# A change to a kernel

A Trainium2 kernel in raw Bass. Each change is traced through the code before it is run; then its result is given, and at the end why.

## The inputs

From the reference program:

~~~python
kernel_name = 'mk_vit_tower_d2_tok_img1024_r4_d8ce14'
~~~

The reference program's inputs, by name, type and shape:

~~~text
x: float32 [16, 3, 96, 96]
L0_tok_W_lin: float32 [256, 768]
L0_tok_b_lin: float32 [256]
L0_tok_class_token: float32 [1, 1, 256]
L0_tok_position_embeddings: float32 [1, 37, 256]
L0_attn_w_q: float32 [256, 1024]
L0_attn_w_k: float32 [256, 1024]
L0_attn_w_v: float32 [256, 1024]
L0_attn_w_o: float32 [1024, 256]
L0_attn_rel_bias_table: float32 [32, 16]
L0_ffn_router_w: float32 [7, 256]
L0_ffn_w_gate: float32 [7, 256, 1024]
L0_ffn_w_up: float32 [7, 256, 1024]
L0_ffn_w_down: float32 [7, 1024, 256]
L0_ffn_sw_gate: float32 [1, 256, 1024]
L0_ffn_sw_up: float32 [1, 256, 1024]
L0_ffn_sw_down: float32 [1, 1024, 256]
L1_attn_W_delta: float32 [256, 256]
L1_attn_b_delta: float32 [256]
L1_attn_W_value: float32 [256, 256]
L1_attn_b_value: float32 [256]
L1_ffn_W_r: float32 [256, 256]
L1_ffn_W_k: float32 [256, 256]
L1_ffn_W_v: float32 [256, 256]
L1_ffn_mu_r: float32 [256]
L1_ffn_mu_k: float32 [256]
~~~

## The kernel

This version passes the check below. Parts that the changes do not touch are left out, as marked.

~~~python
import math
from contextlib import ExitStack
import numpy as np
import concourse.bass as bass
from concourse import mybir
F32 = mybir.dt.float32
F32R = mybir.dt.float32r
ACT = mybir.ActivationFunctionType
ALU = mybir.AluOpType
AX = mybir.AxisListType
P = 128
B = 16
# ... lines 13 to 15 left out
T = NP + 1
N = B * T
# ... lines 18 to 21 left out
HEADS = 16
DH = 64
INNER = HEADS * DH
HP = INNER // P
# ... lines 26 to 28 left out
HID = 1024
# ... lines 30 to 32 left out
C = 2
NC = N // C
# ... lines 35 to 38 left out
VG = 5
NT = 640
TT = NT // P
TA = NC // P
T2 = 2 * T
RT = 64
QR = RT + T
VR = T2 + T
SC = 8 * T2
# ... lines 48 to 50 left out
W1 = KD * HID
BUCKETS = 32
EPS = 1e-5
MC = [(0, 0), (1, 0), (0, 1), (1, 1)]
PB_POS, PB_CLS, PB_BLIN, PB_BD, PB_BV, PB_MUR, PB_MUK, PB_WR = 0, 74, 76, 78, 80, 82, 84, 86
PB = PB_WR + KD * E
CB_OH, CB_ID, CB_TRI = 0, 100, 100 + P
# ... lines 58 to 66 left out
BACK = KH * C - FRONT
# ... lines 68 to 71 left out
def pat(a, off, *dims):
    return bass.AP(a.tensor, a.offset + off, [list(a.ap[0])] + [list(d) for d in dims])
def vit_tower(nc, blocks, par, const, table, w_q, w_k, w_v, w_o, w_gate, w_up, w_down, w_l1, out):
    ctx = ExitStack()
    with ctx:
        def sb(name, cols, dt=F32):
            return ctx.enter_context(nc.sbuf_tensor(name, [P, cols], dt))
        def sem(name):
            return ctx.enter_context(nc.semaphore(name))
        ws = sb("w_stage", 3 * W1)
        vreg = sb("v_region", PAIRS * INNER)
        hT = sb("hT", KD * N)
        xnf = sb("xn_f32", KD * NT)
        xc = sb("x_centred", KD * N)
        sq = sb("x_squared", KD * N)
        rstd = sb("rstd", N)
        eps = sb("eps", 1)
        qb = sb("q_buf", 2 * NT)
        kb = sb("k_buf", 2 * N)
# ... lines 91 to 97 stand in the diff
        ones = sb("ones_over_d", P)
        zero = sb("zeros", P)
        blank = sb("blank_rows", 2 * D)
        small = sb("small", 24)
        wh = sb("w_hi", 3 * W1, F32R)
        wl = sb("w_lo", 3 * W1, F32R)
        cr = sb("c_region", 2 * HP * N, F32R)
        xs = sb("xn_split", 2 * KD * NT, F32R)
        xh, xl = xs[:, 0:KD * NT], xs[:, KD * NT:2 * KD * NT]
        ps = ctx.enter_context(nc.psum_tensor("ps", [P, 8, 512], F32))
# ... lines 108 to 110 left out
        PW = KF * NPC * C
# ... lines 112 to 117 left out
        def patch_at(k, c):
            return slice((k * C + c) * NPC, (k * C + c + 1) * NPC)
        patch_h, patch_l = cr[:, 0:PW], cr[:, PW:2 * PW]
        v_all = vreg[:, :]
# ... lines 122 to 125 left out
        V_ROWS = (VR, VR, P, 3 * T + T - 2 * GIVEN, P)
# ... lines 127 to 129 left out
        def v_half(g, n):
            if V_PAIR[g] is None:
                return sq[0:V_ROWS[g], n * 512:(n + 1) * 512]
            o = V_PAIR[g] * INNER + n * 512
            return v_all[0:V_ROWS[g], o:o + 512]
        def v_tokens(g, k):
# ... lines 136 to 138 left out
            return (x[:, k * NT + V_FIRST[g] * T:k * NT + V_FIRST[g] * T + r] for x in (xh, xl))
        def v_rows_of(pair, r0, n):
            return v_all[r0:r0 + n, pair * INNER:(pair + 1) * INNER]
        ctx_h, ctx_l = cr[:, 0:HP * N], cr[:, HP * N:2 * HP * N]
# ... lines 143 to 186 left out
        ident = cb[:, CB_ID:CB_ID + P]
# ... lines 188 to 194 left out
        s = {n: sem(n) for n in (
# ... lines 196 to 199 left out
            "pt_mm pt_ev ctx_mm ctx_hi ctx_lo wo_mm "
# ... lines 201 to 208 left out
        d_late = [sem(f"d_late{i}") for i in range(C)]
        d_vm = [sem(f"d_vm{i}") for i in range(C)]
        d_w = [sem(f"d_w{i}") for i in range(3)]
        w_hi = [sem(f"w_hi{i}") for i in range(3)]
# ... lines 213 to 220 left out
        def bank(k, cols=512, off=0):
            return ps[:, k, off:off + cols]
# ... lines 223 to 230 left out
        def piece(a, n, rows=KH):
            if n == "dn":
                return a[:, 2 * W1:2 * W1 + rows * D]
            return pat(a[:], (n[0] == "u") * W1 + int(n[1]) * (HID // 2), [HID, KD], [1, HID // 2])
        def tokens(t):
            return min(P, N - t * P)
        def columns(a, p, h):
            return pat(a[:], p * W1 + h * (INNER // 2), [INNER, KD], [1, INNER // 2])
        def unit(u):
            return (u // KH, u % KH) if u < KH else (1, u - KH + KH * C - FRONT if u < FRONT else u - FRONT)
# ... lines 241 to 251 stand in the diff
            return 4 if n == 1 else 6
        def var_bank(L, c):
            if L == 1:
                return bank(6, NC, P * c)
            return bank((4 if L != 2 else 5) + 2 * c, NC)
        def mean_bank(L, c):
            if L == 2:
                return bank(4 + 2 * c, NC)
            if (L, c) == (0, 1):
                return bank(7, NC)
            return bank(6, NC, P) if L == 1 and c == 1 else bank(2 * c, NC)
        STEPS = [(L, c) for L in range(4) for c in range(C)]
# ... lines 264 to 271 left out
        def _(sp):
# ... lines 273 to 276 left out
            for i in range(C):
                r = slice(KF * FB + i * KF // C * NPC, KF * FB + (i + 1) * KF // C * NPC)
# ... lines 279 to 281 left out
            def gather_tokens(g, *pieces):
                at = 0
                for o, n in pieces:
                    sp.dma_start(pat(xv, 2 * KD * P * (g - 3) + at, [P, 2 * KD], [1, n]).bitcast(F32),
                                 pat(xs[:], o, [NT, 2 * KD], [1, n]).bitcast(F32)).then_inc(s["d_xv"], 16)
                    at += n
            def part(p):
                return ws[:, p * W1:(p + 1) * W1]
# ... lines 290 to 299 left out
            sp.wait_ge(s["gap_set"], 1)
# ... lines 301 to 307 left out
            sp.dma_start(part(2).rearrange("p (k n) -> p k n", k=HP), rows(w_o, HP)).then_inc(d_w[2], 16)
            def evicted(g):
                sp.wait_ge(s["v_ev_act"], g + 1)
                sp.wait_ge(s["v_ev_dve"], g + 1)
            def move(c, pair, to, rows):
                sp.dma_start(v_all[to:to + rows.shape[0], pair * INNER:(pair + 1) * INNER], rows).then_inc(d_vm[c], 16)
# ... lines 314 to 325 left out
            sp.wait_ge(s["gap_set"], 4)
# ... lines 327 to 358 left out
            sp.wait_ge(s["sc_ev"], 5)
            load("g0", 0)
            sp.wait_ge(s["sc_ev"], 6)
            fill_rows(1)
            sp.wait_ge(w_lo[1], 1)
            sp.wait_ge(s["sc_ev"], 7)
            load("u0", 0)
            sp.wait_ge(s["sc_ev"], 8)
            fill_rows(2)
            sp.wait_ge(s["sc_ev"], 9)
            load("g1", 0)
            sp.wait_ge(s["sc_ev"], 10)
            fill_rows(3)
            sp.wait_ge(s["sc_ev"], 11)
            load("u1", 0)
            sp.wait_ge(w_lo[2], 2)
            for i in range(2):
                sp.wait_ge(s["sc_ev"], 12 + 2 * i)
# ... lines 377 to 379 left out
            sp.wait_ge(s["sc_ev"], 15)
# ... lines 381 to 402 left out
            sp.dma_start(ws[:, 2 * W1 + KH // 2 * D:2 * W1 + KH // 2 * D + KD * D],
# ... lines 404 to 410 left out
            send(0, 1, 1)
            sp.wait_ge(s["out_ok"], 1)
            send(1, KD, 1)
            sp.wait_ge(s["d_out"], 16 * 3)
        @block.gpsimd
        def _(pool):
            g = nc.gpsimd
            g.memset(zero[:], 0.0).then_inc(s["const_set"], 1)
            g.memset(ones[:], 1.0 / D).then_inc(s["const_set"], 1)
            g.memset(eps[:], EPS).then_inc(s["const_set"], 1)
# ... lines 421 to 427 stand in the diff
            def half_low(n, e):
                pool.wait_ge(hi_e[n], e + 1)
                for k in range(KD):
                    o = W1 + k * HID + int(n[1]) * (HID // 2)
                    r = slice(o, o + HID // 2)
                    w = g.tensor_tensor(wl[:, r], ws[:, r], wh[:, r].bitcast(F32), ALU.subtract)
                w.then_inc(lo_e[n], 1)
            def down_low(e, rows=KH):
                pool.wait_ge(hi_e["dn"], e + 1)
                for k in range(0, rows, 2):
                    r = slice(2 * W1 + k * D, 2 * W1 + (k + 2) * D)
                    w = g.tensor_tensor(wl[:, r], ws[:, r], wh[:, r].bitcast(F32), ALU.subtract)
                w.then_inc(lo_e["dn"], 1)
            for p in (2, 1, 0):
                h = 0 if p == 2 else 1
                pool.wait_ge(w_hi[p], 2)
                if p == 1:
                    pool.wait_ge(s["ln_lo"], 2)
                for k in range(KD):
                    o = p * W1 + k * INNER + h * (INNER // 2)
# ... lines 448 to 470 stand in the diff
            for k in range(KD):
                if k == 1:
                    pool.wait_ge(s["gate_mul"], 1)
                r = slice(W1 + k * HID + HID // 2, W1 + (k + 1) * HID)
                w = g.tensor_tensor(wl[:, r], ws[:, r], wh[:, r].bitcast(F32), ALU.subtract)
            w.then_inc(lo_e["u1"], 1)
            pool.wait_ge(s["d_zero"], 80)
            for t in range(TT):
                pool.wait_ge(s["rows_set"], 1 if t < TA else 2)
                pool.wait_ge(s["xt_ok"], (1, 1, 2, 2, 3)[t])
# ... lines 481 to 505 left out
            with pool.Else():
                def dense_expert(e):
                    def weigh(u):
                        pool.wait_ge(s["gate_mul"], e * 16 + (u + 1 - BACK))
                        pool.wait_ge(s["hid_lo"], e * 16 + (u - 1 - BACK))
                        g.tensor_tensor(wprod_b[:, (u % 2) * NC:(u % 2 + 1) * NC],
                                        prod_b[:, (u % 2) * NC:(u % 2 + 1) * NC],
                                        cbe[:, (u // 8) * NC:(u // 8 + 1) * NC], ALU.mult).then_inc(s["weighted"], 1)
                    def low(u):
                        pool.wait_ge(s["hid_hi"], e * 16 + (u + 1 - BACK))
                        g.tensor_tensor(hid_l[:, (u % 4) * NC:(u % 4 + 1) * NC],
                                        wprod_b[:, (u % 2) * NC:(u % 2 + 1) * NC],
                                        hid_h[:, (u % 4) * NC:(u % 4 + 1) * NC].bitcast(F32),
                                        ALU.subtract).then_inc(s["hid_lo"], 1)
# ... lines 520 to 540 left out
            for c in range(C):
                for m in range(KD):
                    pool.wait_ge(s["ln_xn"], 8 + 2 * c + m)
                    g.tensor_scalar(pat(tmp[4], m * N + c * NC, [T, BC], [1, T]),
                                    pat(xnf[:], m * XW + c * BC * (T + 1), [T + 1, BC], [1, T]),
                                    small[:, 4 + m:5 + m], None, ALU.mult).then_inc(s["mixr_mul"], 1)
            for i, (m, c) in enumerate(MC[:3]):
                r = slice(m * N + c * NC, m * N + (c + 1) * NC)
                pool.wait_ge(s["gated"], i + 1)
                g.tensor_tensor(tmp[5][:, r], hT[:, r], tmp[2][:, r], ALU.add).then_inc(s["out0_ok"], 1)
        @block.scalar
        def _(act):
# ... lines 553 to 556 left out
            def output_high(i):
                r = slice(2 * W1 + i * W1 // 4, 2 * W1 + (i + 1) * W1 // 4)
                act.wait_ge(d_w[2], 32)
                a.activation(wh[:, r], ws[:, r], ACT.Copy).then_inc(w_hi[2], 1)
            def columns_high(p, h):
                act.wait_ge(d_w[p], 16)
                a.activation(columns(wh, p, h), columns(ws, p, h), ACT.Copy).then_inc(w_hi[p], 1)
            for k in range(FULL, KF):
                act.wait_ge(d_patch[k], 16)
                a.activation(wh[:, k * D:(k + 1) * D], wlin_s(k), ACT.Copy).then_inc(s["tok_hi"], 1)
                a.activation(patch_h[:, patch_at(k, 0)], patch_s(k, 0), ACT.Copy).then_inc(s["tok_hi"], 1)
            for k in range(FULL, KF):
                act.wait_ge(d_late[k // (KF // C)], 16)
                a.activation(patch_h[:, patch_at(k, 1)], patch_s(k, 1), ACT.Copy).then_inc(s["tok_hi"], 1)
# ... lines 571 to 580 left out
            def root(L, c):
                r = rstd[:, c * NC:(c + 1) * NC]
                act.wait_ge(s["ln_var"], 2 * L + c + 1)
                a.activation(r, var_bank(L, c), ACT.Ln, bias=eps[:, 0:1]).then_inc(s["ln_log"], 1)
                act.wait_ge(s["ln_log"], 2 * L + c + 1)
                a.activation(r, r, ACT.Exp, scale=-0.5).then_inc(s["ln_rs"], 1)
            def high(L, c):
                act.wait_ge(s["ln_xn"], 2 * L + c + 1)
                a.activation(chunk(xh[:], c, NT), chunk(xnf[:], c, NT), ACT.Copy).then_inc(s["ln_hi"], 1)
            def v_evac(g):
                act.wait_ge(s["v_mm"], 2 * g + 1)
                a.activation(v_half(g, 0), ps[0:V_ROWS[g], v_bank(g, 0), :], ACT.Copy).then_inc(s["v_ev_act"], 1)
# ... lines 593 to 602 left out
            v_evac(0)
# ... lines 604 to 606 left out
            v_evac(1)
            root(0, 1)
            high(0, 1)
            def q_evac(n):
                hp, c = n // 2, n % 2
                act.wait_ge(s["q_mm"], n + 1)
                if hp >= 2:
                    act.wait_ge(s["sc_mm"], 2 * hp - 2)
                a.activation(qb[:, (hp % 2) * NT + c * NC:(hp % 2) * NT + (c + 1) * NC], bank(qk_bank(n), NC),
                             ACT.Copy).then_inc(s["q_ev"], 1)
            def k_evac(n):
                hp, c = n // 2, n % 2
                act.wait_ge(s["k_mm"], n + 1)
                if hp >= 2:
                    act.wait_ge(s["sc_mm"], 2 * hp - 2)
                a.activation(kb[:, (hp % 2) * N + c * NC:(hp % 2) * N + (c + 1) * NC], bank(qk_bank(n) + 1, NC),
                             ACT.Copy).then_inc(s["k_ev"], 1)
# ... lines 624 to 654 stand in the diff
            def shared_down_high(i, done):
                h = slice(2 * W1 + i * W1 // 2, 2 * W1 + (i + 1) * W1 // 2)
                act.wait_ge(d_e["dn"], 32)
                a.activation(wh[:, h], ws[:, h], ACT.Copy).then_inc(done, 1)
            for n in ("g0", "u0", "u1", "g1"):
                piece_high(n, 0)
            square(1, 0)
            root(1, 0)
            high(1, 0)
            preload(ACT.Silu, 7)
# ... lines 665 to 673 left out
            def shared_high(u):
# ... lines 675 to 677 left out
                a.activation(hid_h[:, (u % 4) * NC:(u % 4 + 1) * NC], prod_b[:, (u % 2) * NC:(u % 2 + 1) * NC],
                             ACT.Copy).then_inc(s["hid_hi"], 1)
            def tokens_copy(i):
                n0, n1, b, o = XT[i]
                act.wait_ge(s["xt_mm"], i + 1)
                a.activation(xt_f[:, n0 * P:n1 * P], bank(b, (n1 - n0) * P, o), ACT.Copy).then_inc(s["xt_ok"], 1)
# ... lines 684 to 703 left out
            def weight_exponentials():
                act.wait_ge(s["rt_shift"], 1)
                a.activation(ex, ex, ACT.Exp).then_inc(s["rt_exp"], 1)
            def rows_high(e):
                act.wait_ge(s["xg_mm"], e)
                a.activation(xg(e)[0], turned(e), ACT.Copy).then_inc(s["g_xh"], 1)
# ... lines 710 to 719 left out
            def back_high(i):
                act.wait_ge(s["b_mul"], i + 1)
                a.activation(bh_h[:, i * NC:(i + 1) * NC], prod_k[:, (i % 2) * NC:(i % 2 + 1) * NC],
                             ACT.Copy).then_inc(s["b_hi"], 1)
# ... lines 724 to 735 left out
            def dense_expert(e):
                def high(u):
                    act.wait_ge(s["weighted"], e * 16 + (u - 13))
                    act.wait_ge(s["dn_mm"], e * 16 + (u - 3 - BACK))
                    a.activation(hid_h[:, (u % 4) * NC:(u % 4 + 1) * NC], wprod_b[:, (u % 2) * NC:(u % 2 + 1) * NC],
                                 ACT.Copy).then_inc(s["hid_hi"], 1)
# ... lines 742 to 747 left out
            with act.If(act.value_load(count_i[0:1, 0:1]) <= HELD):
                def gathered_expert(e):
# ... lines 750 to 754 left out
                    def high(i):
                        act.wait_ge(s["g_mul"], x * 4 + (i + 1))
                        a.activation(gh_h[:, i * G:(i + 1) * G], prod_g[:, (i % 2) * G:(i % 2 + 1) * G],
                                     ACT.Copy).then_inc(s["g_hi"], 1)
# ... lines 759 to 791 left out
                    a.activation(y_s[0:SP, o:o + D], bank(4, D)[0:SP, :], ACT.Copy).then_inc(s["y_ok"], 1)
# ... lines 793 to 829 left out
            def delta(c, m):
# ... lines 831 to 833 left out
                a.activation(tmp[0][:, r], bank(4 + i, NC), ACT.Sigmoid,
                             bias=pb[:, PB_BD + m:PB_BD + m + 1]).then_inc(s["ra_sig"], 1)
                act.wait_ge(s["ra_sig"], 2 * i + 1)
                a.activation(tmp[2][:, r], tmp[0][:, r], ACT.Copy, scale=-1.0, bias=1.0).then_inc(s["ra_sig"], 1)
            def previous(c, m):
                act.wait_ge(s["ln_xn"], 8 + 2 * c + m)
                a.activation(pat(tmp[1], m * N + c * NC, [T, BC], [1, T]),
                             pat(xnf[:], m * XW + c * BC * (T + 1), [T + 1, BC], [1, T]),
                             ACT.Copy, scale=small[:, 6 + m:7 + m]).then_inc(s["mix_mul"], 1)
# ... lines 843 to 878 left out
        def _(dve):
# ... lines 880 to 885 left out
            def sub(o, x, hi):
                return v.tensor_tensor(o, x, hi.bitcast(F32), ALU.subtract)
            def columns_low(p, h, ready):
                dve.wait_ge(w_hi[p], ready)
                sub(columns(wl, p, h), columns(ws, p, h), columns(wh, p, h)).then_inc(w_lo[p], 1)
            def patch_low(k, c, split):
                dve.wait_ge(s["tok_hi"], split)
                sub(patch_l[:, patch_at(k, c)], patch_s(k, c), patch_h[:, patch_at(k, c)]).then_inc(s["tok_lo"], 1)
            SPLIT0 = 2 * (KF - FULL)
            for k in range(FULL, KF):
                r = slice(k * D, (k + 1) * D)
                dve.wait_ge(s["tok_hi"], 2 * (k - FULL) + 1)
                sub(wl[:, r], wlin_s(k), wh[:, r]).then_inc(s["tok_lo"], 1)
# ... lines 899 to 904 left out
            def embedded(i):
                m, c = MC[i]
                dve.wait_ge(s["tok_mm"], i + 1)
                v.scalar_tensor_tensor(out=pat(hT[:], m * N + c * NC + 1, [T, BC], [1, NP]),
# ... lines 909 to 911 left out
                                       op0=ALU.add, op1=ALU.add).then_inc(s["h_ready"], 1)
            def centre(L, c):
                dve.wait_ge(s["ln_mean"], 2 * L + c + 1)
                if (L, c) in FINE:
                    for m in range(KD):
                        v.tensor_tensor(rows_of(xc, c, m), rows_of(hT, c, m), mean_bank(L, c),
                                        ALU.subtract).then_inc(s["ln_xc"], 1)
                else:
                    v.tensor_tensor(chunk(xc[:], c), chunk(hT[:], c), pat(mean_bank(L, c), 0, [0, KD], [1, NC]),
                                    ALU.subtract).then_inc(s["ln_xc"], 1)
            def normal(L, c):
                dve.wait_ge(s["ln_rs"], 2 * L + c + 1)
                if (L, c) in FINE:
                    for m in range(KD):
                        v.tensor_tensor(xnf[:, m * NT + c * NC:m * NT + (c + 1) * NC], rows_of(xc, c, m),
                                        rstd[:, c * NC:(c + 1) * NC], ALU.mult).then_inc(s["ln_xn"], 1)
                else:
                    v.tensor_tensor(chunk(xnf[:], c, NT), chunk(xc[:], c), pat(rstd[:], c * NC, [0, KD], [1, NC]),
                                    ALU.mult).then_inc(s["ln_xn"], 1)
            def low(L, c):
                dve.wait_ge(s["ln_hi"], 2 * L + c + 1)
                sub(chunk(xl[:], c, NT), chunk(xnf[:], c, NT), chunk(xh[:], c, NT)).then_inc(s["ln_lo"], 1)
            def v_evac(g):
                dve.wait_ge(s["v_mm"], 2 * g + 2)
                v.tensor_copy(v_half(g, 1), ps[0:V_ROWS[g], v_bank(g, 1), :]).then_inc(s["v_ev_dve"], 1)
# ... lines 937 to 949 left out
            low(0, 0)
            columns_low(1, 0, 1)
            centre(0, 1)
            columns_low(0, 0, 1)
            v_evac(0)
            normal(0, 1)
            v_evac(1)
            low(0, 1)
            dve.wait_ge(s["d_const"], 16)
            v.memset(sel, 0.0).then_inc(s["sel_set"], 1)
# ... lines 960 to 995 stand in the diff
            def add_attention(i):
                m, c = MC[i]
                r = slice(m * N + c * NC, m * N + (c + 1) * NC)
                dve.wait_ge(s["wo_mm"], i + 1)
                v.tensor_tensor(hT[:, r], hT[:, r], bank(6 - 2 * c + m, NC), ALU.add).then_inc(s["h_ready"], 1)
            def shared_down_low(i, ready, done):
                h = slice(2 * W1 + i * W1 // 2, 2 * W1 + (i + 1) * W1 // 2)
                dve.wait_ge(ready, 1)
                sub(wl[:, h], ws[:, h], wh[:, h]).then_inc(done, 1)
            add_attention(0)
# ... lines 1006 to 1012 left out
            gt, eq = sreg[:, 1800:2045], sreg[:, 2045:2290]
# ... lines 1014 to 1016 left out
            def shared_low(u):
# ... lines 1018 to 1021 left out
                sub(hid_l[:, r], prod_b[:, (u % 2) * NC:(u % 2 + 1) * NC], hid_h[:, r]).then_inc(s["hid_lo"], 1)
# ... lines 1023 to 1025 left out
            def rank_experts(t0, t1):
# ... lines 1027 to 1032 left out
                link(v.tensor_tensor(pat(eq, 0, *three), pat(eq, 0, *three),
                                     pat(cb[:], CB_TRI, [0, n], [E, E], [1, E]), ALU.mult))
                link(v.tensor_tensor(gt[:, 0:n * 49], gt[:, 0:n * 49], eq[:, 0:n * 49], ALU.add))
                link(v.tensor_reduce(rank[:, r], pat(gt, 0, [E, n * E], [1, E]), AX.X, ALU.add))
                link(v.tensor_scalar(selm[:, r], rank[:, r], 1.5, None, ALU.is_lt))
                v.tensor_tensor(pat(sel, t0 * 8, [8, n], [1, E]), pat(selm, t0 * E, [E, n], [1, E]),
                                pat(rcb, RB_REAL + t0, [1, n], [0, E]), ALU.mult).then_inc(s["sel_set"], 1)
            def shift_logits():
                link(v.tensor_reduce(mx5, pat(lg, 0, [8, TT], [1, E]), AX.X, ALU.max))
                v.tensor_tensor(pat(ex, 0, [E, TT], [1, E]), pat(lg, 0, [8, TT], [1, E]),
                                pat(mx5, 0, [1, TT], [0, E]), ALU.subtract).then_inc(s["rt_shift"], 1)
            def token_weights():
# ... lines 1045 to 1049 left out
                v.tensor_tensor(pat(comb, 0, [8, TT], [1, E]), pat(ex, 0, [E, TT], [1, E]),
                                pat(sm5, 0, [1, TT], [0, E]), ALU.mult).then_inc(s["comb_set"], 1)
# ... lines 1052 to 1087 left out
            def add_shared(i, done):
                m, c = MC[i]
                r = slice(m * N + c * NC, m * N + (c + 1) * NC)
                v.tensor_tensor(hT[:, r], hT[:, r], bank(4 + i, NC), ALU.add).then_inc(done, 1)
# ... lines 1092 to 1094 left out
            for u in range(FRONT):
# ... lines 1096 to 1100 left out
                v.tensor_tensor(prod_b[:, r], silu_b[:, r], bank(2 * (u % 2) + 1, NC),
                                ALU.mult).then_inc(s["gate_mul"], 1)
# ... lines 1103 to 1137 left out
            def back_mul(i):
# ... lines 1139 to 1143 left out
                v.tensor_tensor(prod_k[:, r], silu_k[:, r], bank(2 * (i % 2) + 1, NC), ALU.mult).then_inc(s["b_mul"], 1)
# ... lines 1145 to 1148 left out
            def weigh(t):
# ... lines 1150 to 1152 left out
                v.scalar_tensor_tensor(out=back0[0:n, o:o + D], in0=back0[0:n, o:o + D],
                                       scalar=tok_w[0:n, t:t + 1], in1=back1[0:n, o:o + D],
                                       op0=ALU.mult, op1=ALU.add).then_inc(s["mixed"], 1)
# ... lines 1156 to 1162 left out
            def dense_expert(e):
                for u in range(16):
# ... lines 1165 to 1167 left out
                    v.tensor_tensor(prod_b[:, r], silu_b[:, r], bank(2 * (u % 2) + 1, NC),
                                    ALU.mult).then_inc(s["gate_mul"], 1)
            link(v.tensor_scalar(small[:, 4:8], pb[:, PB_MUR:PB_MUR + 4], -1.0, 1.0, ALU.mult, ALU.add))
            linked = chain[0]
            with dve.If(dve.value_load(count_i[0:1, 0:1]) <= HELD):
# ... lines 1173 to 1188 left out
                def gathered_expert(e):
                    x, final = e - 1, e == E
                    def gate(i):
                        dve.wait_ge(s["g_silu"], x * 4 + (i + 1))
                        v.tensor_tensor(pat(prod_g, (i % 2) * G, [SLOTS, 2], [1, SLOTS]),
                                        pat(silu_g, (i % 2) * G, [SLOTS, 2], [1, SLOTS]),
                                        pat(bank(2 * (i % 2)), SLOTS, [512, 2], [1, SLOTS]),
                                        ALU.mult).then_inc(s["g_mul"], 1)
# ... lines 1197 to 1217 left out
                    if final:
                        v.tensor_reduce(slot_w, pat(sq[:], 0, [N, ST], [1, N]), AX.X, ALU.add).then_inc(s["slot_ok"], 1)
# ... lines 1220 to 1224 left out
                    if final:
                        dve.wait_ge(s["slot_ok"], 2)
                        for st in range(ST):
                            dve.wait_ge(s["yw_hi"], st + 1)
                            r = slice(st * D, (st + 1) * D)
                            v.scalar_tensor_tensor(out=yw_l[0:SP, r], in0=bank(4 + st, D)[0:SP, :],
                                                   scalar=slot_w[0:SP, st:st + 1],
                                                   in1=yw_h[0:SP, r].bitcast(F32), op0=ALU.mult,
                                                   op1=ALU.subtract).then_inc(s["yw_lo"], 1)
# ... lines 1234 to 1249 left out
                def add_merged(m, c):
                    r = slice(m * N + c * NC, m * N + (c + 1) * NC)
                    v.tensor_tensor(hT[:, r], hT[:, r], bank(4 + 2 * c + m, NC), ALU.add).then_inc(s["h_ready"], 1)
# ... lines 1253 to 1271 left out
            with dve.Else():
# ... lines 1273 to 1286 left out
                with dve.Fori(2, NX) as e:
# ... lines 1288 to 1290 left out
                    sub(piece(wl, "dn"), piece(ws, "dn"), piece(wh, "dn")).then_inc(lo_e["dn"], 1)
# ... lines 1292 to 1319 left out
            def add_state(c, m, scanned):
                r = slice(m * N + c * NC, m * N + (c + 1) * NC)
                dve.wait_ge(s["dve_chain"], scanned)
                v.tensor_tensor(hT[:, r], hT[:, r], tmp[3][:, r], ALU.add).then_inc(s["h_ready"], 1)
            def normal_spread(c):
                dve.wait_ge(s["ln_rs"], 7 + c)
                for m in range(KD):
                    v.tensor_tensor(pat(xnf[:], m * XW + c * BC * (T + 1) + 1, [T + 1, BC], [1, T]),
                                    pat(xc[:], m * N + c * NC, [T, BC], [1, T]),
                                    pat(rstd[:], c * NC, [T, BC], [1, T]), ALU.mult).then_inc(s["ln_xn"], 1)
            def mix(c, k, m):
# ... lines 1331 to 1333 left out
                v.scalar_tensor_tensor(out=pat(tmp[2 + k], m * N + c * NC, [T, BC], [1, T]),
# ... lines 1335 to 1337 left out
                                       op0=ALU.mult, op1=ALU.add).then_inc(s["mix_ok"], 1)
            def relu_square(c):
                dve.wait_ge(s["k_relu"], c + 1)
                dve.wait_ge(s["mix_ok"], 4 * c + 4)
                v.tensor_tensor(chunk(tmp[4], c), chunk(tmp[1], c), chunk(tmp[1], c), ALU.mult).then_inc(s["k_sq"], 1)
# ... lines 1343 to 1366 left out
            for i, (m, c) in enumerate(MC):
# ... lines 1368 to 1373 left out
                else:
                    link(w)
                    v.tensor_tensor(tmp[5][:, r], hT[:, r], tmp[2][:, r], ALU.add).then_inc(s["out_ok"], 1)
        @block.tensor
        def _(pe):
            mm = nc.tensor.matmul
# ... lines 1380 to 1438 left out
            def value(g, n):
                if g >= 2:
                    pe.wait_ge(s["v_ev_act"] if n == 0 else s["v_ev_dve"], g)
                for k in range(KD):
                    x_h, x_l = v_tokens(g, k)
                    w_ = slice(2 * W1 + k * INNER + n * 512, 2 * W1 + k * INNER + (n + 1) * 512)
                    w = three(ps[0:V_ROWS[g], v_bank(g, n), :], x_h, x_l, wh[:, w_], wl[:, w_], k == 0, k == KD - 1)
                w.then_inc(s["v_mm"], 1)
# ... lines 1447 to 1452 left out
            value(0, 1)
            pe.wait_ge(s["up_lo"], 1)
            value(1, 0)
            variance(0, 1)
            value(1, 1)
            pe.wait_ge(s["bias_ev"], 1)
            pe.wait_ge(s["d_const"], 16)
            def project(hp, c, j):
                n = 2 * hp + c
                if n >= 2:
                    pe.wait_ge(s["q_ev"] if j == 0 else s["k_ev"], n)
                if n == HP:
                    pe.wait_ge(s["up_lo"], 3)
                for k in range(KD):
                    w_ = slice(j * W1 + k * INNER + hp * P, j * W1 + k * INNER + (hp + 1) * P)
                    x_ = slice(k * NT + c * NC, k * NT + (c + 1) * NC)
                    w = three(bank(qk_bank(n) + j, NC), wh[:, w_], wl[:, w_], xh[:, x_], xl[:, x_], k == 0, k == KD - 1)
                w.then_inc(s["q_mm"] if j == 0 else s["k_mm"], 1)
            pe.wait_ge(w_lo[0], 1)
            pe.wait_ge(w_lo[1], 1)
            for c in range(C):
                pe.wait_ge(s["ln_lo"], c + 1)
                pe.wait_ge(s["ln_rs"], 2)
                for j in range(2):
                    project(0, c, j)
            def output(m, c, k0, k1):
                for k in range(k0, k1):
                    w_ = slice(2 * W1 + k * D + m * P, 2 * W1 + k * D + (m + 1) * P)
                    x_ = slice(k * N + c * NC, k * N + (c + 1) * NC)
                    w = three(bank(6 - 2 * c + m, NC), wh[:, w_], wl[:, w_], ctx_h[:, x_], ctx_l[:, x_],
                              k == 0, k == HP - 1)
                if k1 == HP:
# ... lines 1485 to 1559 stand in the diff
            output(1, 1, 1, HP)
            def gate_up(e, u):
                shared = isinstance(e, int) and e == 0
                c, j = unit(u) if shared else (u // KH, u % KH)
                if not (shared and u < 2):
                    pe.wait_ge(s["gate_mul"], u - 1 if shared else e * 16 + (u - 1 - BACK))
                for q in range(2):
                    for k in range(KD):
                        w_ = slice(q * W1 + k * HID + j * P, q * W1 + k * HID + (j + 1) * P)
                        x_ = slice(k * NT + c * NC, k * NT + (c + 1) * NC)
                        w = three(bank(2 * (u % 2) + q, NC), wh[:, w_], wl[:, w_], xh[:, x_], xl[:, x_],
                                  k == 0, k == KD - 1)
                w.then_inc(s["gu_mm"], 1)
            def down(e, u, first=False):
# ... lines 1574 to 1577 left out
                for m in range(KD):
                    w_ = slice(2 * W1 + j * D + m * P, 2 * W1 + j * D + (m + 1) * P)
# ... lines 1580 to 1582 left out
            def logits(t0, t1, normed):
                pe.wait_ge(s["ln_xn"], normed)
                for t in range(t0, t1):
                    for k in range(KD):
                        w = mm(bank(route_bank(t), E, LG0 + t * 8), xnf[:, k * NT + t * P:k * NT + (t + 1) * P],
                               pb[:, PB_WR + k * E:PB_WR + (k + 1) * E], start=(k == 0), stop=(k == KD - 1))
                w.then_inc(s["rt_mm"], 1)
            def turn_tokens(i):
# ... lines 1591 to 1595 left out
                for n in range(n0, n1):
                    t, k = n // KD, n % KD
                    w = nc.tensor.transpose(bank(b, P, o + (n - n0) * P),
                                            xnf[:, k * NT + t * P:k * NT + (t + 1) * P], ident)
# ... lines 1600 to 1701 left out
            def gate(c, w_i, m):
# ... lines 1703 to 1705 left out
                full(bank(i + 4 * (w_i == 0), NC), w_i, m, xnf, c * NC, NT, ready=6 if c else None).then_inc(s["ra_mm"], 1)
            def project(c, w_i, x, mixed):
                pe.wait_ge(s["mix_ok"], mixed)
                for m in range(KD):
                    b = KD * c + m + (4 if w_i == 2 else 0)
                    full(bank(b, NC), w_i, m, x, c * NC, N).then_inc(s["rk_mm"], 1)
# ... lines 1712 to 1839 left out
            with pe.Else():
# ... lines 1841 to 1856 left out
                for i in range(KD):
                    mm(bank(4 + i, P), zero[:], ident, start=False, stop=True).then_inc(s["moe_mm"], 1)
# ... lines 1859 to 1864 left out
def bucket_onehot():
    rp = np.arange(100) - (T - 1)
    half, exact = BUCKETS // 2, BUCKETS // 4
# ... lines 1868 to 1920 left out
~~~

## The check

Each version is built for the chip and then run in the instruction-level simulator with its race detector on. The run must end, and the outputs must be finite and agree with the reference within bounds. A version can fail by a data race, a semaphore race, a deadlock, NaN or inf, wrong values, a read of memory that it has not written, or a refusal by the build. The simulator fills memory that was never written with NaN and refuses most reads of bytes that still belong to an earlier tile.

## Change 1, to the kernel above

~~~diff
--- before.py
+++ after.py
@@ -91,7 +91,7 @@
         sreg = sb("s_region", 3072)
         ptb = sb("probs_T", 2 * 592)
         bias = sb("bias_pair", HEADS * T)
-        stat = sb("softmax_stats", 3 * 3 * 8)
+        stat = sb("softmax_stats", 4 * 3 * 8)
         pb = sb("params", PB)
         cb = sb("consts", CB)
         tb = sb("bias_table", HEADS)
@@ -241,11 +241,14 @@
         def image(half, j, b, a):
             return 8 * half + 4 * j + 2 * b + a
         def tiles8(t):
-            return pat(sreg[0:QR, :], (t % 3) * SC, [T2, 8], [1, T])
+            return pat(sreg[0:QR, :], (t % 4) * SC, [T2, 8], [1, T])
         def context_of(a, hp, c):
             return pat(a, hp * N + c * NC, [4 * T, 2], [2 * T, 2], [1, 2 * T])
-        def context_banks():
-            return pat(ps[:, 4, :], 0, [2 * T, 2], [512, 2], [1, 2 * T])
+        def context_at(u):
+            return (0, 0) if u == 2 * HP - 1 else (4, u % 2 * 4 * T)
+        def context_banks(u):
+            b, o = context_at(u)
+            return pat(ps[:, b, :], o, [2 * T, 2], [512, 2], [1, 2 * T])
         def v_bank(g, n):
             return 2 * g + n if g < 2 else 2 + n
         def qk_bank(n):
@@ -421,7 +424,7 @@
             for a in (xnf, xh, xl):
                 g.memset(pat(a[:], N, [NT, KD], [1, NT - N]).bitcast(F32), 0.0).then_inc(s["pad_set"], 1)
             g.memset(bias[0:QR, :], 0.0).then_inc(s["gap_set"], 1)
-            g.memset(sreg[0:QR, 0:3 * SC], 0.0).then_inc(s["gap_set"], 1)
+            g.memset(sreg[0:QR, 0:4 * SC], 0.0).then_inc(s["gap_set"], 1)
             g.memset(blank[0:SP, :], 0.0).then_inc(s["const_set"], 1)
             for pair in (PPC + 1, PPC + 2):
                 g.memset(v_all[0:VR, pair * INNER:(pair + 1) * INNER], 0.0).then_inc(s["gap_set"], 1)
@@ -448,23 +451,24 @@
                     r = slice(o, o + INNER // 2)
                     w = g.tensor_tensor(wl[:, r], ws[:, r], wh[:, r].bitcast(F32), ALU.subtract)
                 w.then_inc(s["up_lo"], 1)
-            for t in range(2 * HP + 1):
-                if t < 2 * HP:
-                    pool.wait_ge(s["maxed"], t + 1)
-                    sc = tiles8(t)
-                    g.tensor_tensor(sc, sc, pat(stat[0:QR, :], (t % 3) * 24, [1, 8], [0, T]),
-                                    ALU.subtract).then_inc(s["shifted"], 1)
-                if t >= 1:
-                    u = t - 1
-                    pool.wait_ge(s["recip"], u + 1)
-                    sc = tiles8(u)
-                    g.tensor_tensor(sc, sc, pat(stat[0:QR, :], (u % 3) * 24 + 16, [1, 8], [0, T]),
-                                    ALU.mult).then_inc(s["normed"], 1)
-                if 4 <= t < 8:
-                    r = slice(2 * W1 + (t - 4) * W1 // 4, 2 * W1 + (t - 3) * W1 // 4)
-                    pool.wait_ge(w_hi[2], t - 1)
+            def shift_scores(t):
+                pool.wait_ge(s["maxed"], t + 1)
+                g.tensor_tensor(tiles8(t), tiles8(t), pat(stat[0:QR, :], (t % 4) * 24, [1, 8], [0, T]),
+                                ALU.subtract).then_inc(s["shifted"], 1)
+            def normalise_scores(t):
+                pool.wait_ge(s["recip"], t + 1)
+                g.tensor_tensor(tiles8(t), tiles8(t), pat(stat[0:QR, :], (t % 4) * 24 + 16, [1, 8], [0, T]),
+                                ALU.mult).then_inc(s["normed"], 1)
+            for p in range(HP):
+                shift_scores(2 * p)
+                shift_scores(2 * p + 1)
+                normalise_scores(2 * p)
+                normalise_scores(2 * p + 1)
+                if 2 <= p < 6:
+                    r = slice(2 * W1 + (p - 2) * W1 // 4, 2 * W1 + (p - 1) * W1 // 4)
+                    pool.wait_ge(w_hi[2], p + 1)
                     w = g.tensor_tensor(wl[:, r], ws[:, r], wh[:, r].bitcast(F32), ALU.subtract)
-                    if t == 7:
+                    if p == 5:
                         w.then_inc(w_lo[2], 1)
             half_low("u0", 0)
             pool.wait_ge(hi_e["u1"], 1)
@@ -624,31 +628,41 @@
             for n in range(2):
                 q_evac(n)
                 k_evac(n)
-            for t in range(2 * HP + 2):
-                if t >= 2:
-                    v = t - 2
-                    act.wait_ge(s["pt_mm"], v + 1)
-                    if v >= 2:
-                        act.wait_ge(s["ctx_mm"], v - 1)
-                    a.activation(pat(ptb[0:VR, :], (v % 2) * NC, [T, 8], [1, T]),
-                                 pat(ps[0:VR, 2, :], 0, [RT, 8], [1, T]), ACT.Copy).then_inc(s["pt_ev"], 1)
-                if t == 1:
-                    v_evac(4)
-                if t + 2 < 2 * HP:
-                    q_evac(t + 2)
-                    k_evac(t + 2)
-                if t < 2 * HP:
-                    act.wait_ge(s["shifted"], t + 1)
-                    a.activation(tiles8(t), tiles8(t), ACT.Exp).then_inc(s["expd"], 1)
-                if t == 0:
-                    v_evac(2)
-                    v_evac(3)
-                if t >= 2:
-                    act.wait_ge(s["ctx_mm"], v + 1)
-                    hp, c = v // 2, v % 2
-                    a.activation(context_of(ctx_h, hp, c), context_banks(), ACT.Copy).then_inc(s["ctx_hi"], 1)
-                if 3 <= t < 7:
-                    output_high(t - 3)
+            def turned_probs(u):
+                act.wait_ge(s["pt_mm"], u + 1)
+                if u >= 2:
+                    act.wait_ge(s["ctx_mm"], u - 1)
+                a.activation(pat(ptb[0:VR, :], (u % 2) * NC, [T, 8], [1, T]),
+                             pat(ps[0:VR, 2 + u % 2, :], 0, [RT, 8], [1, T]), ACT.Copy).then_inc(s["pt_ev"], 1)
+            def exponentials(t):
+                act.wait_ge(s["shifted"], t + 1)
+                a.activation(tiles8(t), tiles8(t), ACT.Exp).then_inc(s["expd"], 1)
+            def context_high(u):
+                act.wait_ge(s["ctx_mm"], u + 1 if u >= 2 * HP - 2 else u // 2 * 2 + 2)
+                a.activation(context_of(ctx_h, u // 2, u % 2), context_banks(u), ACT.Copy).then_inc(s["ctx_hi"], 1)
+            q_evac(2)
+            exponentials(0)
+            k_evac(2)
+            exponentials(1)
+            v_evac(2)
+            v_evac(3)
+            q_evac(3)
+            k_evac(3)
+            v_evac(4)
+            for p in range(1, HP + 1):
+                turned_probs(2 * p - 2)
+                turned_probs(2 * p - 1)
+                for t in (2 * p, 2 * p + 1):
+                    if p + 1 < HP:
+                        q_evac(t + 2)
+                    if p < HP:
+                        exponentials(t)
+                    if p + 1 < HP:
+                        k_evac(t + 2)
+                if 2 <= p < 6:
+                    output_high(p - 2)
+                context_high(2 * p - 2)
+                context_high(2 * p - 1)
             def piece_high(n, e, rows=KH):
                 act.wait_ge(d_e[n], e * 16 + (32 if n == "dn" else 16))
                 a.activation(piece(wh, n, rows), piece(ws, n, rows), ACT.Copy).then_inc(hi_e[n], 1)
@@ -960,36 +974,42 @@
             dve.wait_ge(s["sel_set"], 1)
             dve.wait_ge(s["d_bias"], 32)
             dve.wait_ge(s["gap_set"], 2)
-            for t in range(2 * HP + 3):
-                if t < 2 * HP:
-                    hp = t // 2
-                    dve.wait_ge(s["sc_mm"], t + 1)
-                    if t >= 3:
-                        dve.wait_ge(s["pt_mm"], t - 2)
-                    v.tensor_tensor(pat(sreg[0:QR, :], (t % 3) * SC, [4 * T2, 2], [T2, 4], [1, T]),
-                                    pat(ps[0:QR, 0, :], 0, [512, 2], [T, 4], [1, T]),
-                                    pat(bias[0:QR, :], 2 * hp * T, [T, 2], [0, 4], [1, T]),
-                                    ALU.add).then_inc(s["sc_ev"], 1)
-                    dve.wait_ge(s["sc_ev"], t + 1)
-                    v.tensor_reduce(stat[0:QR, (t % 3) * 24:(t % 3) * 24 + 8], tiles8(t),
-                                    AX.X, ALU.max).then_inc(s["maxed"], 1)
-                if t >= 3:
-                    u = t - 3
-                    hp, c = u // 2, u % 2
-                    dve.wait_ge(s["ctx_hi"], u + 1)
-                    sub(context_of(ctx_l, hp, c), context_banks(), context_of(ctx_h, hp, c)).then_inc(s["ctx_lo"], 1)
-                if 1 <= t <= 2 * HP:
-                    u = t - 1
-                    sm, rc = (stat[0:QR, (u % 3) * 24 + 8 * k:(u % 3) * 24 + 8 * k + 8] for k in (1, 2))
-                    dve.wait_ge(s["expd"], u + 1)
-                    v.tensor_reduce(sm, tiles8(u), AX.X, ALU.add).then_inc(s["summed"], 1)
-                    dve.wait_ge(s["summed"], u + 1)
-                    v.reciprocal(rc, sm).then_inc(s["recip"], 1)
-                if t == 0:
-                    v_evac(2)
-                    v_evac(3)
-                if t == 1:
-                    v_evac(4)
+            def add_bias(t):
+                dve.wait_ge(s["sc_mm"], t // 2 * 2 + 2)
+                if t >= 4:
+                    dve.wait_ge(s["pt_mm"], t - 3)
+                v.tensor_tensor(pat(sreg[0:QR, :], (t % 4) * SC, [4 * T2, 2], [T2, 4], [1, T]),
+                                pat(ps[0:QR, 0, :], t % 2 * 4 * T, [512, 2], [T, 4], [1, T]),
+                                pat(bias[0:QR, :], t // 2 * 2 * T, [T, 2], [0, 4], [1, T]),
+                                ALU.add).then_inc(s["sc_ev"], 1)
+            def largest(t):
+                dve.wait_ge(s["sc_ev"], t + 1)
+                v.tensor_reduce(stat[0:QR, (t % 4) * 24:(t % 4) * 24 + 8], tiles8(t),
+                                AX.X, ALU.max).then_inc(s["maxed"], 1)
+            def context_low(u):
+                hp, c = u // 2, u % 2
+                dve.wait_ge(s["ctx_hi"], u + 1 if u >= 2 * HP - 2 else u // 2 * 2 + 2)
+                sub(context_of(ctx_l, hp, c), context_banks(u), context_of(ctx_h, hp, c)).then_inc(s["ctx_lo"], 1)
+            def sums(t):
+                sm, rc = (stat[0:QR, (t % 4) * 24 + 8 * k:(t % 4) * 24 + 8 * k + 8] for k in (1, 2))
+                dve.wait_ge(s["expd"], t + 1)
+                v.tensor_reduce(sm, tiles8(t), AX.X, ALU.add).then_inc(s["summed"], 1)
+                dve.wait_ge(s["summed"], t + 1)
+                v.reciprocal(rc, sm).then_inc(s["recip"], 1)
+            for p in range(HP + 2):
+                if p < HP:
+                    for t in (2 * p, 2 * p + 1):
+                        add_bias(t)
+                        largest(t)
+                if p >= 2:
+                    context_low(2 * p - 4)
+                    context_low(2 * p - 3)
+                if p < HP:
+                    sums(2 * p)
+                    sums(2 * p + 1)
+                if p == 0:
+                    for g in (2, 3, 4):
+                        v_evac(g)
             def piece_low(n, e):
                 dve.wait_ge(hi_e[n], e + 1)
                 sub(piece(wl, n), piece(ws, n), piece(wh, n)).then_inc(lo_e[n], 1)
@@ -1485,75 +1505,98 @@
                     w.then_inc(s["wo_mm"], 1)
             pe.wait_ge(s["v_ev_act"], 1)
             pe.wait_ge(s["v_ev_dve"], 1)
-            for t in range(2 * HP + 2):
-                if t < 2 * HP:
-                    hp, half = t // 2, t % 2
-                    pe.wait_ge(s["q_ev"], t + 1)
-                    pe.wait_ge(s["k_ev"], t + 1)
-                    if t >= 1:
-                        pe.wait_ge(s["sc_ev"], t)
-                    for jb in range(4):
-                        for a_, hd in ((0, 0), (0, 1), (1, 0), (1, 1)):
-                            i = image(half, jb // 2, jb % 2, a_)
-                            r = slice(64 * hd, 64 * hd + 64)
-                            w = mm(ps[RT * a_:RT * a_ + T, hd, jb * T:(jb + 1) * T],
-                                   qb[r, (hp % 2) * NT + i * T:(hp % 2) * NT + (i + 1) * T],
-                                   kb[r, (hp % 2) * N + i * T:(hp % 2) * N + (i + 1) * T],
-                                   start=True, stop=True)
-                    w.then_inc(s["sc_mm"], 1)
-                if t >= 2:
-                    u = t - 2
-                    pe.wait_ge(s["normed"], u + 1)
-                    if u == 0:
-                        pe.wait_ge(s["v_ev_act"], VG)
-                        pe.wait_ge(s["v_ev_dve"], VG)
-                    if u >= 1:
-                        pe.wait_ge(s["pt_ev"], u)
-                    for g in range(4):
-                        o = (u % 3) * SC + g * 2 * T2
-                        w = nc.tensor.transpose(ps[0:VR, 2, g * 2 * RT:g * 2 * RT + QR],
-                                                sreg[0:QR, o:o + VR], ident[0:QR, 0:QR])
-                    w.then_inc(s["pt_mm"], 1)
-                if t + 2 < 2 * HP:
-                    if t == 1:
-                        for n in range(2):
-                            value(4, n)
-                    project(t // 2 + 1, t % 2, 0)
-                    project(t // 2 + 1, t % 2, 1)
-                    if t == 0:
+            def scores(t):
+                hp, half = t // 2, t % 2
+                pe.wait_ge(s["q_ev"], t + 1)
+                pe.wait_ge(s["k_ev"], t + 1)
+                if half == 0 and t:
+                    pe.wait_ge(s["sc_ev"], t)
+                for jb in range(4):
+                    for a_, hd in ((0, 0), (0, 1), (1, 0), (1, 1)):
+                        i = image(half, jb // 2, jb % 2, a_)
+                        r = slice(64 * hd, 64 * hd + 64)
+                        o = (4 * half + jb) * T
+                        w = mm(ps[RT * a_:RT * a_ + T, hd, o:o + T],
+                               qb[r, (hp % 2) * NT + i * T:(hp % 2) * NT + (i + 1) * T],
+                               kb[r, (hp % 2) * N + i * T:(hp % 2) * N + (i + 1) * T],
+                               start=True, stop=True)
+                w.then_inc(s["sc_mm"], 1)
+            def turn_probs(u):
+                pe.wait_ge(s["normed"], u + 1)
+                if u == 0:
+                    pe.wait_ge(s["v_ev_act"], VG)
+                    pe.wait_ge(s["v_ev_dve"], VG)
+                if u >= 2:
+                    pe.wait_ge(s["pt_ev"], u - 1)
+                for g in range(4):
+                    o = (u % 4) * SC + g * 2 * T2
+                    w = nc.tensor.transpose(ps[0:VR, 2 + u % 2, g * 2 * RT:g * 2 * RT + QR],
+                                            sreg[0:QR, o:o + VR], ident[0:QR, 0:QR])
+                w.then_inc(s["pt_mm"], 1)
+            def contexts(u):
+                hp, half = u // 2, u % 2
+                pe.wait_ge(s["pt_ev"], u + 1)
+                if u < C:
+                    pe.wait_ge(d_vm[u], (64, 96)[u])
+                if half == 0 and u:
+                    pe.wait_ge(s["ctx_lo"], u)
+                if u == 2 * HP - 1:
+                    pe.wait_ge(s["sc_ev"], 2 * HP)
+                b0, o0 = context_at(u)
+                for j, a_ in ((0, 0), (0, 1), (1, 0), (1, 1)):
+                    vo = (4 * half + 2 * j + a_) * INNER + hp * P
+                    for b, hd in ((0, 0), (0, 1), (1, 0), (1, 1)):
+                        po = (u % 2) * NC + (2 * hd + j) * T2 + a_ * T
+                        k_ = slice(RT * b, RT * b + T + b * (T2 - RT))
+                        o = o0 + (2 * j + a_) * T
+                        w = mm(ps[64 * hd:64 * hd + 64, b0 + b, o:o + T],
+                               v_all[k_, vo + hd * DH:vo + (hd + 1) * DH],
+                               ptb[k_, po:po + T], start=True, stop=True)
+                w.then_inc(s["ctx_mm"], 1)
+            for p in range(HP):
+                scores(2 * p)
+                scores(2 * p + 1)
+                if p >= 1:
+                    turn_probs(2 * p - 2)
+                    turn_probs(2 * p - 1)
+                if p + 1 < HP:
+                    project(p + 1, 0, 0)
+                    project(p + 1, 0, 1)
+                    if p == 0:
                         for g in (2, 3):
                             if g == 3:
                                 pe.wait_ge(s["d_xv"], 80)
                             for n in range(2):
                                 value(g, n)
+                    project(p + 1, 1, 0)
+                    project(p + 1, 1, 1)
+                    if p == 0:
+                        for n in range(2):
+                            value(4, n)
                 else:
-                    m, late = t % 2, t >= 2 * HP
-                    pe.wait_ge(s["q_ev"] if m == 0 else s["k_ev"], 2 * HP)
+                    pe.wait_ge(s["q_ev"], 2 * HP)
+                    pe.wait_ge(s["k_ev"], 2 * HP)
                     pe.wait_ge(w_lo[2], 2)
-                    pe.wait_ge(s["ctx_lo"], 2 * HP - 3 if late else 2 * HP - 7)
-                    output(m, 0, *((4, HP - 1) if late else (0, 4)))
-                if t >= 2:
-                    hp, half = u // 2, u % 2
-                    pe.wait_ge(s["pt_ev"], u + 1)
-                    if u < C:
-                        pe.wait_ge(d_vm[u], (64, 96)[u])
-                    if u >= 1:
-                        pe.wait_ge(s["ctx_lo"], u)
-                    for j, a_ in ((0, 0), (0, 1), (1, 0), (1, 1)):
-                        vo = (4 * half + 2 * j + a_) * INNER + hp * P
-                        for b, hd in ((0, 0), (0, 1), (1, 0), (1, 1)):
-                            po = (u % 2) * NC + (2 * hd + j) * T2 + a_ * T
-                            k_ = slice(RT * b, RT * b + T + b * (T2 - RT))
-                            w = mm(ps[64 * hd:64 * hd + 64, 4 + b, (2 * j + a_) * T:(2 * j + a_ + 1) * T],
-                                   v_all[k_, vo + hd * DH:vo + (hd + 1) * DH],
-                                   ptb[k_, po:po + T], start=True, stop=True)
-                    w.then_inc(s["ctx_mm"], 1)
+                    pe.wait_ge(s["ctx_lo"], 2 * HP - 9)
+                    output(0, 0, 0, 4)
+                    output(1, 0, 0, 4)
+                if p >= 1:
+                    contexts(2 * p - 2)
+                    contexts(2 * p - 1)
+            turn_probs(2 * HP - 2)
+            output(0, 0, 4, HP - 2)
+            turn_probs(2 * HP - 1)
+            pe.wait_ge(s["ctx_lo"], 2 * HP - 3)
+            output(0, 0, HP - 2, HP - 1)
+            contexts(2 * HP - 2)
+            output(1, 0, 4, HP - 1)
+            contexts(2 * HP - 1)
             pe.wait_ge(s["ctx_lo"], 2 * HP - 1)
             output(0, 0, HP - 1, HP)
             output(1, 0, HP - 1, HP)
-            pe.wait_ge(s["ctx_lo"], 2 * HP)
             output(0, 1, 0, HP // 2)
             mean(1, 0)
+            pe.wait_ge(s["ctx_lo"], 2 * HP)
             output(0, 1, HP // 2, HP)
             output(1, 1, 0, 1)
             variance(1, 0)
~~~

### Trace

1. Hunks in order.
 - `stat` grows from 72 to 96 columns.
 - `tiles8` and the `sreg` slots go mod 3 to mod 4. `context_banks()` becomes `context_banks(u)`: banks 4/5 at column offset 0 or 4T, or banks 0/1 for u = 15.
 - The GpSimd memset of `sreg` covers 4*SC. Its softmax loop goes by pairs.
 - The ScalarE loop goes by pairs, with `turned_probs` reading bank 2 + u%2.
 - The VectorE loop goes by pairs (`add_bias`, `largest`, `context_low`, `sums`).
 - The TensorE loop goes by pairs, with a new tail of `turn_probs`, `output` and `contexts`.

2. Sizes. `PB_CLS` = 74 with KD = 2 gives T = 37, so T2 = 74, NC = 296, SC = 592, QR = 101, VR = 111 and HP = 8. Four slots take 2368 of the 3072 `sreg` columns. `stat` needs 4*24 = 96, as declared; growth is 96 bytes per partition. Scores fill columns 0..295 of banks 0/1, contexts 0..295 of banks 4/5, and transposes end at 3*128+101 = 485. All fit 512.

3. Does slot 3 (1776..2367) meet another live view? `gt`/`eq` at 1800..2289 are written by VectorE in the ranking, after `context_low(15)`, whose chain covers all uses of slot 3. `sel` is zeroed before attention and its address is left out. It waits on `d_const`, which `sreg` would not need, but that proves nothing. This place stays open.

4. Unwritten reads. `add_bias` reads `ps[0:QR, 0, ...]` including gap rows 37..63, now to column 295. The values of group 0 wrote 111 rows by 512 columns in banks 0/1 (`v_bank(0,n)` = n), so the bytes exist. Gap columns of slot 3 are zeroed by the widened memset, before `dve.wait_ge(s["gap_set"], 2)`. Rows 0..110 of banks 2 and 3 come from the transposes.

5. Score banks. `scores(2p)` waits `sc_ev >= 2p`, so both earlier evictions are done. `scores(2p+1)` has no wait of its own, so could VectorE read bank 0 meanwhile? `add_bias(t)` waits `sc_mm >= t//2*2+2`: for t = 4 that is 6, both halves. The read offset `t%2*4*T` matches `(4*half+jb)*T`.

6. Slot reuse. `add_bias(4)` waits `pt_mm >= 1`, so transpose 0 has read slot 0. That transpose followed `normed >= 1`, so GpSimd is done with stat slot 0. For t = 15 the wait is 12, transpose 11.

7. Transposed banks. `turn_probs(u)` waits `pt_ev >= u-1`, so ScalarE has drained u-2, the previous user of that bank; the other bank may be read meanwhile, and PSUM rules forbid only a shared bank and quadrant. Values 2..4 used banks 2/3, and u = 0 waits `v_ev_act`, `v_ev_dve` >= 5. `ptb` reuse: `turned_probs(u)` waits `ctx_mm >= u-1`.

8. Context banks. Pair (0,1) sits at offsets 0 and 148. `context_high(0)` and `context_low(0)` wait for count 2, so neither TensorE nor ScalarE is in banks 4/5 when the other engine reads. The next even u waits `ctx_lo >= u`. For the last pair, `context_high(14)` waits 15 while `contexts(15)` writes banks 0/1, after `sc_ev >= 16`. VectorE may read u = 14 in banks 4/5 while ScalarE reads u = 15 in 0/1; the banks differ. Row tiles stay apart: b selects both row group and bank.

9. Deadlock, first trip. TensorE: scores 0, 1, project n=2, values 2, 3, project n=3, value 4. ScalarE: `q_evac(2)`, exp 0, `k_evac(2)`, exp 1, `v_evac(2)`, `v_evac(3)`, `q_evac(3)`, `k_evac(3)`, `v_evac(4)`. Project n=3 needs `q_ev`, `k_ev` >= 3, given before `v_evac(2)`. Value 3 needs `v_ev_dve` >= 3; VectorE gets there after sums 0, 1, which need only exps 0, 1. `v_evac(4)` on VectorE needs `v_mm` 10, reached without later VectorE work.

10. Middle trip p = 3. Scores 6, 7 need `q_ev`, `k_ev` 8 from ScalarE trip 2. Transposes 4, 5 need `normed` 6, from GpSimd trip 2. `contexts(4)` needs `ctx_lo` 4, from VectorE trip 3 after `add_bias(7)`; that needs `ctx_hi` 4 from ScalarE trip 2 and `contexts(3)` of TensorE trip 2. ScalarE `q_evac(8)` waits `sc_mm` 6. No edge points forward.

11. Last trip. `w_lo[2] >= 2` comes from GpSimd p = 5 after `w_hi[2] >= 6`: two value increments plus four `output_high`, the fourth at ScalarE p = 5. The first `output_high` follows `pt_mm >= 3`, behind `value(4,1)` on TensorE, whose matmuls complete in order; the weight overwrite is safe. `contexts(14)` needs `ctx_lo` 14 and `pt_ev` 15; both follow from trip 7 and `turn_probs(14)`.

12. Output counts for c = 0. Head pairs 0..3 need u = 6: wait 7. Head pairs 4, 5 need `ctx_lo` 11: `contexts(12)` already waited 12. Head pair 6 needs 13, waited; head pair 7 needs 15, waited. For c = 1, head pairs 0..3 are covered, and bank 4 is free because `context_low(14)` gives 15. Head pairs 4..7 follow `ctx_lo` 16.

13. `mean(1, 0)` writes `bank(0, NC)` before the wait for 16, while bank 0 held u = 15. Can it strike `context_low(15)`? The body of `mean` is left out; it averages `hT`, which `add_attention` must first update. VectorE issues `add_attention(0)` after `context_low(15)`, and the Trainium skill states VectorE's queue is strict FIFO, with the next operation not starting until the pipe empties. ScalarE's read precedes through `ctx_hi >= 16`. So an `h_ready` wait would order it; that wait is in unseen lines but is independently needed by the data.

14. Weight staging: SP's `sc_ev >= 5` wait ahead of an overwrite of `ws` now implies `pt_mm >= 1`, hence `normed >= 1`, hence GpSimd past its weight subtractions. SP's waits on `sc_ev` count the same sixteen increments.

15. No printed line yields a fault. The riskiest new access is the u = 15 context in banks 0/1 ahead of `mean(1, 0)`, closed by VectorE's order of `context_low(15)` before `add_attention`; the unseen address of `sel` is the remaining doubt. A pass is forecast.

Verdict before the run: it passes the check (chance of passing: 80 in 100).

### Result

The version passed the check.

## Why change 1 passed

A near version failed with a data race:

~~~text
PsumBankConflict: PSUM bank conflict (core 0): DVE READ(ps) and the earlier Activation READ(ps) both use PSUM bank 4, partitions 0-31, and nothing orders them: the earlier instruction is Activation instruction #51 and engine DVE is only synchronized with Activation instructions through #50.
Prior Instruction I-835 : ACT Activation wait:S[ctx_mm]>=2 out=[dt.float32r@c_region_set+296:[[9472, 128], [1, 296]]] in=[dt.float32@ps_set+2196:[[4096, 128], [74, 2], [512, 2], [1, 74]], 0, 1, 0] func=ActivationFunctionType.Copy  update:S[ctx_hi]++1
[cut]
~~~

From that version to this one:

~~~diff
--- before.py
+++ after.py
@@ -989,5 +989,5 @@
             def context_low(u):
                 hp, c = u // 2, u % 2
-                dve.wait_ge(s["ctx_hi"], u + 1)
+                dve.wait_ge(s["ctx_hi"], u + 1 if u >= 2 * HP - 2 else u // 2 * 2 + 2)
                 sub(context_of(ctx_l, hp, c), context_banks(u), context_of(ctx_h, hp, c)).then_inc(s["ctx_lo"], 1)
             def sums(t):
~~~

The easiest place to break is the sharing of PSUM banks 4 and 5 by two contexts. `context_at` puts u = 0 at column 0 and u = 1 at 4T = 148 of the same banks.

The line that keeps it right is `dve.wait_ge(s["ctx_hi"], u + 1 if u >= 2 * HP - 2 else u // 2 * 2 + 2)`. `context_low(0)` waits for 2, so both ScalarE reads are over before VectorE reads either half.

The near version waited for `u + 1`, which is 1 for u = 0. Its message shows the ScalarE read at ps+2196 = 4*512 + 148, after `ctx_mm` >= 2: `context_high(1)`. VectorE was synchronized only through #50, one short of #51. The VectorE partner is likely `context_low(0)`, which the message does not name.

The deciding rule is in the Trainium skill's PSUM page: two engines may not be in one bank and quadrant together, reads against reads included, even at disjoint columns. The message agrees.

For u = 14 and 15, `u + 1` suffices, since u = 15 sits in banks 0/1. The earlier kernel waited `u + 1` safely: it held one context at a time, and the next context's matmuls waited `ctx_lo` >= u.

On a chip. No chip run of this version is shown, and a pass in the simulator leaves that open.

The trace in hindsight. The forecast was right. Step 8 decided it: "`context_high(0)` and `context_low(0)` wait for count 2", with the last pair in separate banks.

Step 5 is false in "`scores(2p+1)` has no wait of its own": it waits `q_ev` and `k_ev` for t + 1, and only the `sc_ev` wait is missing.

Step 13 is false in "the next operation not starting until the pipe empties": the Trainium skill's VectorE page adds that a next op that is not held starts earlier. Strict FIFO stands.

Step 14 is too broad in "GpSimd past its weight subtractions": GpSimd makes four more in its softmax loop, at p = 2 to 5, after `normed` reaches 1. Those read `ws` from column 2*W1, which `piece` does not give to "g0", so the conclusion stands.

Steps 3 and 13 rested on left-out lines, the address of `sel` and the body of `mean`. The pass settles both for the simulator only.

To carry over. When a change packs two tiles into one PSUM bank, check that each engine's wait covers the other engine's accesses to both tiles, reads included, and not just to its own columns.
